# A change to a kernel

A Trainium2 kernel in raw Bass. Each change is traced through the code before it is run; then its result is given, and at the end why.

## The inputs

From the reference program:

~~~python
kernel_name = 'mk_metaformer_d2_conv_nhwc256_r4_5b2418'
~~~

The reference program's inputs, by name, type and shape:

~~~text
x: float32 [8, 56, 56, 64]
L0_conv_W: float32 [64, 64]
L0_ffn_gate_w: float32 [64, 16]
L0_ffn_gate_b: float32 [16]
L0_ffn_w1: float32 [16, 64, 128]
L0_ffn_w2: float32 [16, 64, 128]
L0_ffn_w3: float32 [16, 128, 64]
L1_conv_offset_w: float32 [3, 3, 64, 27]
L1_conv_offset_b: float32 [1, 1, 1, 27]
L1_conv_dcn_weight: float32 [64, 64, 3, 3]
L1_ffn_attention_mask: float32 [8, 1, 1, 1024]
L1_ffn_wr: float32 [64, 1]
L1_ffn_br: float32 [1]
L1_ffn_w1: float32 [64, 256]
L1_ffn_b1: float32 [256]
L1_ffn_w2: float32 [256, 64]
L1_ffn_b2: float32 [64]
~~~

## The kernel

This version passes the check below. Parts that the changes do not touch are left out, as marked.

~~~python
from contextlib import ExitStack
import numpy as np
import concourse.bass as bass
from concourse import mybir
ACT_STEPS = (0, 3, 6)
FFN_CUT = (2, 4)
MIX_SAMPLE, MIX_EVAC, MIX_ADD, MIX_WEIGH = (0, 2, 4, 6), (1, 3, 5), 7, (0, 1, 3, 5, 7)
MOE_SAMPLE, MOE_EVAC, MOE_ADD, MOE_WEIGH = (0, 2, 4, 6), (2, 4, 6), 7, (0, 1, 3, 5, 7)
def metaformer_kernel(nc, x, conv_w, gate_w, gate_b, w1, w2, w3, off_w, off_b, dcn_w, wr, br, f1, fb1, f2, fb2,
                      ident_in, grid_in, rank_in, pick_in, tri_in, bits_in, out):
    f32, f16, i32, u32 = mybir.dt.float32, mybir.dt.float16, mybir.dt.int32, mybir.dt.uint32
    ALU, ACT, AX = mybir.AluOpType, mybir.ActivationFunctionType, mybir.AxisListType
    B, H, W, C = x.shape
    N = H * W
    TP = 2 * W
    T = N // TP
    E, HID = w1.shape[0], w1.shape[2]
    FH = f1.shape[1]
    TAPS = 9
    CT = 4
    CW = CT * TP
    NCH = T // CT
    IW = 392
    JB = 4
    SPB = 2 * JB
    BPH = T // JB
    SPH = SPB * BPH
    SPI = 2 * SPH
    OC = 32
    SIDE = W + 2
    XS = 256.0
    KTOP = int(0.5 * N) - 1
    LNC_EPS, LNT_EPS = 1e-6, 1e-5
# ... lines 34 to 42 left out
    with ctx:
        def sb(name, shape, dt=f32):
            return ctx.enter_context(nc.sbuf_tensor(name, shape, dt))
# ... lines 46 to 75 left out
        fb2r = sb("fb2r", [TP, C])
# ... lines 77 to 80 left out
        descale = sb("descale", [128, NW])
        xin = sb("xin", [TP, T, C])
        xln = sb("xln", [TP, T, C])
        xm = sb("xm", [TP, T, C])
        tmp = sb("tmp", [TP, T, C])
# ... lines 86 to 92 stand in the diff
        xn_hh = sb("xn_hh", [128, N], f16)
        xn_ll = sb("xn_ll", [128, N], f16)
        xf = sb("xf", [128, N], f16)
        dT = xn_hh
        padded = sb("padded", [128, SIDE * SIDE], f16)
# ... lines 98 to 101 left out
        silu = work[:, 0:2 * CW].rearrange("p (q n) -> p q n", q=2)
        hid = work[:, 2 * CW:6 * CW].rearrange("p (q n) -> p q n", q=4)
# ... lines 104 to 113 left out
        om_cm = sb("om_cm", [128, CW])
# ... lines 115 to 124 left out
        share = small_flat[:, 0:2 * CW].rearrange("p (q n) -> p q n", q=2)
        scaled_y = small_flat[:, 2 * CW:4 * CW].rearrange("p (q n) -> p q n", q=2)
        w_all = sb("w_all", [TP, B + 1, T])
        w_img = w_all[:, 1:B + 1, :]
# ... lines 129 to 138 left out
        PS = [ctx.enter_context(nc.psum_tensor(f"PS{i}", [128, 2, 512], f32)) for i in range(4)]
        S = [PS[0][:, 0, :], PS[0][:, 1, :], PS[1][:, 0, :], PS[1][:, 1, :]]
        Y0, Y1, D0, D1 = PS[2][:, 0, :], PS[2][:, 1, :], PS[3][:, 0, :], PS[3][:, 1, :]
        s = {n: ctx.enter_context(nc.semaphore(n)) for n in """
            w_loaded w_staged w_taken amax_done amax_red stage_zero table_zeroed const_done
            x_loaded x1_added centered squared var_done std_done scaled h_cast split_done tr_done tr_cm
            sim_done relu_done sq_act sq_dve mixed xj_ready z_done z_ready y_done
            logits_done sm_shift sm_exp disp_split disp_tr disp_cm
# ... lines 147 to 153 stand in the diff
        V, A, P, GP = nc.vector, nc.scalar, nc.tensor, nc.gpsimd
        block = ctx.enter_context(nc.Block())
        def bc(ap, axis, n):
            v = ap.unsqueeze(axis)
            shape = list(v.shape)
            shape[axis] = n
            return v.to_broadcast(shape)
        def tm_dram(t, k):
            return t[bass.ds(k, 1), :, :].rearrange("a (t p) c -> p (a t) c", p=TP)
# ... lines 163 to 169 left out
        def _(sp):
            x_flat = x.rearrange("b h w c -> b (h w) c")
            def load_x(k):
                sp.dma_start(xin[:, :, :], tm_dram(x_flat, k)).then_inc(s["x_loaded"], 16)
            def write_table(k):
                sp.wait_ge(s["geo_ln"], k + 1)
                for slot, (dy, dx) in enumerate(((1, 1), (1, 0), (0, 1), (0, 0))):
                    tv = table.rearrange("(y x) (s c) -> x y s c", x=SIDE, c=C)
                    for r in range(2):
                        dst = tv[dx:dx + W, dy + r:dy + r + H, slot, :].rearrange("x (t two) c -> x t two c", two=2)[:, :, 0, :]
                        sp.dma_start(dst, xln[r * W:(r + 1) * W, :, :]).then_inc(s["table_written"], 16)
            def store_x3(b):
                sp.wait_ge(s["skip_added"], b + 1)
                sp.dma_start(tm_dram(x3_dram, b), xB[:, :, :]).then_inc(s["x3_stored"], 16)
            def store_yw(f):
                sp.wait_ge(s["yw_done"], f + 1)
                sp.dma_start(tm_dram(yw_dram, f), yw[:, :, :]).then_inc(s["yw_stored"], 16)
            load_x(0)
            sp.wait_ge(s["bias_zero"], 1)
            loads = [(ident[:, :], ident_in), (ident2[0:C, :], ident_in[0:C, 0:C]), (ident2[C:128, :], ident_in[0:C, 0:C]),
# ... lines 190 to 196 left out
                     (fb2r[:, :], fb2.to_broadcast([TP, C]))]
            with nc.allow_non_contiguous_dma(reason="small constants"):
                for dst, src in loads:
                    sp.dma_start(dst, src).then_inc(s["w_loaded"], 16)
            for w, dst in ((w1, stage), (w2, stage2)):
                for h in range(2):
                    sp.dma_start(dst[h * C:(h + 1) * C, 0:E * HID].rearrange("c (e h) -> c e h", e=E),
                                 w.rearrange("e c h -> c e h")).then_inc(s["w_staged"], 16)
            sp.wait_ge(s["w_taken"], 1)
            with nc.allow_non_contiguous_dma(reason="small weights"):
                for h in range(2):
                    r = slice(h * C, (h + 1) * C)
                    for dst, src in ((stage[r, 0:E], gate_w), (stage[r, 768:769], wr), (stage[r, 1024:1024 + FH], f1),
                                     (stage[r, 64:64 + TAPS * OC].rearrange("c (t o) -> c t o", o=OC)[:, :, 0:27],
                                      off_w.rearrange("(t c) o -> c t o", c=C))):
                        sp.dma_start(dst, src).then_inc(s["w_staged"], 16)
# ... lines 213 to 237 left out
            sp.wait_ge(s["x3_stored"], 16 * B)
            sp.wait_ge(s["yw_stored"], 16 * (B + 1))
            for k in range(B):
# ... lines 241 to 243 left out
                sp.dma_start((x1, xin)[q][:, :, :], tm_dram(x3_dram, k)).then_inc(s[f"x3_back{q}"], 16)
                sp.dma_start((tmp, xln)[q][:, :, :], tm_dram(yw_dram, k + 1)).then_inc(s[f"yw_back{q}"], 16)
        @block.gpsimd
        def _(pool):
            for n in range(2):
                pool.wait_ge(s["amax_done"], n + 1)
                a, b = ((0, 2), (2, NW))[n]
                GP.partition_all_reduce(amax_all[:, a:b], amax[:, a:b], 128, bass.bass_isa.ReduceOp.max).then_inc(s["amax_red"], 1)
            def step(cell):
                GP.tensor_tensor(pool_cell[:, cell:cell + 1], pool_cell[:, 0:1], pool_cell[:, 0:1], ALU.add).then_inc(s["pool_step"], 1)
            def gather_tile(b, u, q, first=False):
# ... lines 255 to 258 left out
                GP.tensor_copy(index_now[:, q, :], index[:, bass.ds((u * 2 + q) * TAPS, TAPS)]).then_inc(s["pool_step"], 1)
                pool.wait_ge(s["pool_step"], n + 2)
                step(3 + q)
                for tap in range(TAPS):
                    GP.indirect_dma_start(G[0:TP, q, tap * 4 * C:(tap + 1) * 4 * C], None, table,
                                          bass.IndirectOffsetOnAxis(ap=index_now[:, q, tap:tap + 1], axis=0)).then_inc(gath[q], 16)
# ... lines 265 to 275 left out
        def _(dve):
            red = lambda o, i, op=ALU.add: V.tensor_reduce(o, i, AX.X, op)
# ... lines 278 to 290 left out
            def magnitudes(tensors):
                for col, src in tensors:
                    red(amax[:, col:col + 1], src, ALU.max)
                    red(amin[:, col:col + 1], src, ALU.min)
                dve.drain()
                for col, _src in tensors:
                    V.scalar_tensor_tensor(amax[:, col:col + 1], amin[:, col:col + 1], -1.0, amax[:, col:col + 1], ALU.mult, ALU.max)
# ... lines 298 to 318 left out
            magnitudes([(col, src) for col, _h, _l, src in pieces])
# ... lines 320 to 326 left out
            for col, h, l, src in pieces:
                split_weights(h, l, src, col)
# ... lines 329 to 335 left out
            def weigh(b, t, q, u, piece):
                g = G[0:TP, q, :].rearrange("p (n s c) -> p n s c", n=TAPS, s=4)
                if piece < 3:
# ... lines 339 to 342 left out
                    w = corner_w[:, :, :].rearrange("p n s -> p (n s)")[:, bass.ds(t * (4 * TAPS) + piece * n, n)]
                    V.tensor_tensor(g, g, bc(w, 2, C), ALU.mult)
                else:
                    dve.drain()
                    if piece == 3:
                        V.tensor_tensor(g[:, :, 0:2, :], g[:, :, 0:2, :], g[:, :, 2:4, :], ALU.add)
                    else:
                        V.tensor_tensor(value[:, q, :].rearrange("p (n c) -> p n c", n=TAPS), g[:, :, 0, :], g[:, :, 1, :],
                                        ALU.add).then_inc(s["valued"], 1)
            def sample_add(b, t):
# ... lines 353 to 361 stand in the diff
            def ln_var(squares, q, eps, n):
                dve.wait_ge(s["squared"], n + 1)
                red(st[:, q, 2, :], squares[:, :, :])
                dve.drain()
                V.tensor_scalar(st[:, q, 3, :], st[:, q, 2, :], 1.0 / C, eps, ALU.mult, ALU.add).then_inc(s["var_done"], 1)
            def ln_scale(centered, q, r):
                dve.wait_ge(s["std_done"], r + 1)
                V.reciprocal(st[:, q, 5, :], st[:, q, 4, :])
                dve.drain()
                V.tensor_scalar(st[:, q, 5, :], st[:, q, 5, :], XS, None, ALU.mult)
                dve.drain()
                V.tensor_tensor(tmp[:, :, :], centered[:, :, :], bc(st[:, q, 5, :], 2, C), ALU.mult).then_inc(s["scaled"], 1)
            def split_l(n, half):
                dve.wait_ge(s["h_cast"], n + 1)
                if half is None:
                    V.tensor_tensor(split[:, :, 2 * C:4 * C].rearrange("p t (a c) -> p t a c", a=2), bc(tmp[:, :, :], 2, 2),
                                    split[:, :, 0:2 * C].rearrange("p t (a c) -> p t a c", a=2), ALU.subtract).then_inc(s["split_done"], 1)
# ... lines 379 to 405 stand in the diff
            def mixer_body(g, half_no, tile, nxt):
                for u in range(SPB):
                    if u in DVE_STEPS:
                        dve.wait_ge(s["relu_done"], g + u + 1)
# ... lines 410 to 415 left out
            def mixer(k, back):
# ... lines 417 to 419 left out
                for half in range(2):
                    g0 = k * SPI + half * SPH
                    t0 = half * BPH
                    with dve.Fori(0, BPH // 2) as bb:
                        for v in range(2):
                            j = bb * 2 + v
                            nt = t0 + v + 1
                            nxt = (k - 1, bb * 2 + nt, nt % 2, bb + nt // 2) if back else None
                            mixer_body(g0 + j * SPB, k * 2 + half, (k - 1, j + t0) if back else None, nxt)
                    j = BPH - 1
                    nt = t0 + j + 1
                    mixer_body(g0 + j * SPB, k * 2 + half, (k - 1, t0 + j) if back else None,
                               (k - 1, nt, nt % 2, nt // 2) if back else None)
                    for m in range(2):
                        dve.wait_ge(s["y_done"], k * 4 + half * 2 + m + 1)
                        r = slice(half * 14 + m * 7, half * 14 + m * 7 + 7)
                        V.tensor_tensor(x1[:, r, :], xin[:, r, :], S[m][0:TP, 0:7 * C].rearrange("p (t c) -> p t c", c=C),
                                        ALU.add).then_inc(s["x1_added"], 1)
            def gate(k):
# ... lines 439 to 446 left out
                def rd(o, a, op):
                    red(o, a, op)
                    dve.drain()
                def first_max(oh, top, src):
                    rd(top, src, ALU.max)
                    tt(oh, src, bc(top, 2, E), ALU.is_equal)
                    tt(c, oh, bc(rank[:, :], 1, T), ALU.mult)
                    rd(den, c, ALU.max)
                    tt(oh, c, bc(den, 2, E), ALU.is_equal)
# ... lines 456 to 458 left out
                tt(p, p, bc(gbias[:, :], 1, T), ALU.add)
                rd(m, p, ALU.max)
                V.tensor_tensor(p, p, bc(m, 2, E), ALU.subtract).then_inc(s["sm_shift"], 1)
                dve.wait_ge(s["sm_exp"], k + 1)
                rd(m, p, ALU.add)
                V.reciprocal(r, m)
                dve.drain()
                tt(p, p, bc(r, 2, E), ALU.mult)
                first_max(o1, m1, p)
                V.scalar_tensor_tensor(p, o1, -2.0, p, ALU.mult, ALU.add)
                dve.drain()
                first_max(o2, m2, p)
                tt(den, m1, m2, ALU.add)
                V.reciprocal(r, den)
# ... lines 473 to 475 left out
                tt(o1, o1, bc(m1, 2, E), ALU.mult)
                tt(o2, o2, bc(m2, 2, E), ALU.mult)
                V.scalar_tensor_tensor(disp[:, :, :], o1, 1.0, o2, ALU.mult, ALU.add)
                dve.drain()
                V.tensor_scalar(disp[:, :, :], disp[:, :, :], XS, None, ALU.mult)
# ... lines 481 to 484 left out
            def experts_chunk(k, c, tiles, nexts):
                n0 = k * (NCH * E) + c * E
                p0 = k * (NCH * E // 2) + c * (E // 2)
                def scale_pair(p):
                    dve.wait_ge(s["share_ready"], p0 + p + 1)
                    dve.wait_ge(s["down_done"], p0 + p + 1)
                    V.tensor_tensor(scaled_y[:, p % 2, :], Y0[:, 0:CW], share[:, p % 2, :], ALU.mult).then_inc(s["scaled_done"], 1)
                for e in range(E):
                    dve.wait_ge(s["silu_done"], n0 + e + 1)
                    V.scalar_tensor_tensor(hid[:, e % 4, :], S[2 + e % 2][:, 0:CW], descale[:, MOE2:MOE2 + 1], silu[:, e % 2, :],
# ... lines 495 to 501 left out
                scale_pair(E // 2 - 1)
                dve.wait_ge(s["ytm_done"], k * NCH + c + 1)
                xt = x1[:, :, :].rearrange("p t c -> p (t c)")[:, bass.ds(c * (CT * C), CT * C)].rearrange("p (t c) -> p t c", t=CT)
                y = D1[0:TP, :].rearrange("p (t h c) -> p t h c", t=CT, h=2)
# ... lines 506 to 512 stand in the diff
                V.tensor_tensor(v18(0), om[:, :, 0:18], base, ALU.add)
                dve.drain()
                V.tensor_scalar(v18(0), v18(0), 0.0, float(H + 1), ALU.max, ALU.min)
                dve.drain()
                V.tensor_copy(v18(1).bitcast(i32), v18(0))
                dve.drain()
                V.tensor_copy(v18(2), v18(1).bitcast(i32))
                dve.drain()
                V.tensor_tensor(v18(1), v18(2), v18(0), ALU.is_gt)
                dve.drain()
                V.tensor_tensor(v18(1), v18(2), v18(1), ALU.subtract)
                dve.drain()
# ... lines 525 to 530 stand in the diff
                V.tensor_copy(index[:, :], small[:, 4, 0:T * TAPS])
                dve.drain()
                dve.wait_ge(s["mask_out"], k * 2 + 2)
                m = mask[:, :, :].rearrange("p t n -> p (t n)")
                a0, a1 = small[:, 0, 0:T * TAPS], small[:, 4, 0:T * TAPS]
                V.tensor_tensor(a0, yx(3)[:, :, 0], m, ALU.mult)
                V.tensor_tensor(a1, yx(2)[:, :, 0], m, ALU.mult)
                dve.drain()
                V.tensor_tensor(corner_w[:, :, 0], a0, yx(3)[:, :, 1], ALU.mult)
                V.tensor_tensor(corner_w[:, :, 1], a0, yx(2)[:, :, 1], ALU.mult)
                V.tensor_tensor(corner_w[:, :, 2], a1, yx(3)[:, :, 1], ALU.mult)
                V.tensor_tensor(corner_w[:, :, 3], a1, yx(2)[:, :, 1], ALU.mult)
                if has_back:
                    dve.wait_ge(s["x3_stored"], 16 * k)
                V.tensor_copy(xB[:, :, :], x1[:, :, :])
                dve.drain()
# ... lines 547 to 561 stand in the diff
                bk = 1 if back else 0
                mixer(k, back)
                dve.drain()
                ln_center(xm, x1[:, :, :], 0)
                ln_var(tmp, 0, LNT_EPS, n0)
                ln_scale(xm, 0, r0)
                split_l(n0, 0)
                gate(k)
                def chunk(c, last):
                    tiles = [(k - 1, c * 2 + 14 + i) for i in range(2)] if back else None
                    nexts = [(k - 1, c * 2 + 15, 1, c + 7), None if last else (k - 1, c * 2 + 16, 0, c + 8)] if back else None
                    experts_chunk(k, c, tiles, nexts)
                with dve.Fori(0, NCH - 1) as c:
                    chunk(c, False)
                chunk(NCH - 1, True)
                dve.drain()
                if back:
                    dve.wait_ge(s["table_written"], k * 128)
                ln_center(xln, x1[:, :, :], 0)
                if back:
                    ln_center(xm, xB[:, :, :], 1)
# ... lines 583 to 600 stand in the diff
            image(0, False, True)
# ... lines 602 to 608 stand in the diff
                        weigh(B - 1, u * 2 + q, q, u, piece)
                    sample_add(B - 1, u * 2 + q)
            dve.drain()
            ln_center(xm, xB[:, :, :], 1)
            ln_var(split_f, 1, LNT_EPS, 4 * B - 1)
            ln_scale(xm, 1, 5 * B - 1)
# ... lines 615 to 621 stand in the diff
                dve.drain()
                V.memset(kf[:, 6, :], 0.0).then_inc(s["count_in"], 1)
                dve.wait_ge(s["count_done"], n + 1)
            dve.drain()
            sgn, kth, got, thr, need, zed = (kf[:, i, :] for i in (0, 1, 2, 3, 4, 5))
# ... lines 627 to 632 left out
            V.tensor_scalar(sgn, got, 2.0, -1.0, ALU.mult, ALU.add)
            V.tensor_scalar(kth, got, float(KTOP - (N - KTOP + 1)), float(N - KTOP + 1), ALU.mult, ALU.add)
            dve.drain()
            V.tensor_tensor(key, w_img, bc(sgn, 2, T), ALU.mult)
            with dve.Fori(0, 31) as i:
                bit = bits[:, bass.ds(i, 1)].to_broadcast([TP, B])
# ... lines 639 to 641 left out
                V.tensor_tensor(hit, key, bc(ki[:, 1, :].bitcast(f32), 2, T), ALU.is_ge)
# ... lines 643 to 652 left out
            V.tensor_tensor(sel[:, :, :], w_img, bc(thr, 2, T), ALU.is_gt)
            V.tensor_tensor(eqf, w_img, bc(thr, 2, T), ALU.is_equal)
# ... lines 655 to 657 left out
            V.tensor_scalar(need, D0[0:TP, 0:B], -1.0, float(KTOP), ALU.mult, ALU.add).then_inc(s["tie_in"], 1)
# ... lines 659 to 667 left out
            for sh in (1, 2, 4, 8, 16):
                V.tensor_copy(o[:, :, 0:sh], a[:, :, 0:sh])
                V.tensor_tensor(o[:, :, sh:T], a[:, :, sh:T], a[:, :, 0:T - sh], ALU.add)
                dve.drain()
                a, o = o, a
            V.tensor_tensor(pre, pre, a, ALU.add)
            dve.drain()
            V.tensor_tensor(pre, pre, bc(need, 2, T), ALU.is_lt)
# ... lines 676 to 678 left out
            V.tensor_tensor(sel[:, :, :], sel[:, :, :], pre, ALU.add)
            dve.drain()
            for k in range(B):
# ... lines 682 to 687 left out
                V.tensor_tensor(xv, xv, yv, ALU.add).then_inc(s["fin_ready"], 1)
        @block.scalar
        def _(act):
            def sqrt_round(r, q=0):
                act.wait_ge(s["var_done"], r + 1)
                A.activation(st[:, q, 4, :], st[:, q, 3, :], ACT.Sqrt).then_inc(s["std_done"], 1)
            def square(n, dst, src):
                act.wait_ge(s["centered"], n + 1)
                A.activation(dst[:, :, :], src[:, :, :], ACT.Square).then_inc(s["squared"], 1)
            def cast_h(n, half):
                act.wait_ge(s["scaled"], n + 1)
                if half is None:
                    A.activation(split[:, :, 0:2 * C].rearrange("p t (a c) -> p t a c", a=2), bc(tmp[:, :, :], 2, 2),
                                 ACT.Copy).then_inc(s["h_cast"], 1)
                else:
                    A.activation(split[:, :, half * 2 * C:half * 2 * C + C], tmp[:, :, :], ACT.Copy).then_inc(s["h_cast"], 1)
            def sample_evac(b, t, stage):
                n = b * T + t + 1
                if stage == 0:
                    act.wait_ge(s["val_tr"], n * 2 - 1)
                    A.activation(val_cm[:, 0:4 * TP], D0[:, 0:4 * TP], ACT.Copy).then_inc(s["val_ready"], 1)
                if stage == 1:
                    act.wait_ge(s["val_tr"], n * 2)
                    A.activation(val_cm[:, 4 * TP:5 * TP], D0[:, 0:TP], ACT.Copy).then_inc(s["val_ready"], 1)
                if stage == 2:
                    act.wait_ge(s["conv_done"], n)
                    A.activation(dcn_cm[:, :], D0[:, 128:128 + TP], ACT.Copy).then_inc(s["conv_ready"], 1)
            def stage_sources(par, j0):
                A.activation(xj[:, par, :, :].rearrange("p j c -> p (j c)"),
                             xm[:, :, :].rearrange("p t c -> p (t c)")[:, bass.ds(j0 * C, JB * C)], ACT.Copy).then_inc(s["xj_ready"], 1)
            def relu_step(s_no, u):
                act.wait_ge(s["sim_done"], s_no + 1)
                A.activation(relu[:, u % 2], PS[u % 2][0:TP, :, 0:IW], ACT.Relu).then_inc(s["relu_done"], 1)
            def mixer_body(g, body_no, half_no, tile, first, last, next_sources):
                for u in range(SPB):
                    if u + 1 < SPB or not last:
                        v = (u - 1) % SPB
                        no = body_no + (0 if u else -1)
                        if not (first and u == 0):
# ... lines 727 to 731 left out
                    if u in ACT_STEPS:
                        act.wait_ge(s["relu_done"], g + u + 1)
                        act.wait_ge(s["mixed"], 2 * half_no + g + u + 1)
                        A.activation(sq[:, u % 2], relu[:, u % 2], ACT.Square).then_inc(s["sq_act"], 1)
# ... lines 736 to 740 left out
            def mixer(k, back):
                for half in range(2):
# ... lines 743 to 746 left out
                    def body(j, v, first, last):
                        mixer_body(g0 + j * SPB, hn * BPH + j, hn, (k - 1, j + half * BPH) if back else None, first, last,
# ... lines 749 to 751 left out
                    with act.Fori(1, BPH // 2) as bb:
# ... lines 753 to 756 left out
                    for blk in range(4):
                        r = (blk % 2) * C
                        ins = A.activation(z_cm[:, blk * IW:(blk + 1) * IW], (Y0, Y1)[blk // 2][r:r + C, 0:IW], ACT.Copy,
                                           scale=1.0 / XS ** 4)
                    ins.then_inc(s["z_ready"], 1)
            def experts_chunk(k, c, tiles):
                n0 = k * (NCH * E) + c * E
                p0 = k * (NCH * E // 2) + c * (E // 2)
                for e in range(E):
                    act.wait_ge(s["up_done"], n0 + e + 1)
                    A.activation(silu[:, e % 2, :], S[e % 2][:, 0:CW], ACT.Silu, scale=descale[:, MOE1:MOE1 + 1]).then_inc(s["silu_done"], 1)
                    if tiles and e % 8 in MOE_EVAC:
                        sample_evac(*tiles[e // 8], MOE_EVAC.index(e % 8))
                    if e % 2:
                        act.wait_ge(s["share_done"], p0 + e // 2 + 1)
                        A.activation(share[:, e // 2 % 2, :], Y1[:, 0:CW], ACT.Copy, scale=1.0 / XS).then_inc(s["share_ready"], 1)
            def ffn(f, first=0, end=NCH):
                for c in range(first, end):
                    for m in range(2):
# ... lines 776 to 791 stand in the diff
                mixer(k, back)
                square(n0, tmp, xm)
                sqrt_round(r0)
                cast_h(n0, 0)
                evac_tr(c0, [xn_hl[:, c * CW:(c + 1) * CW] for c in range(NCH)])
                act.wait_ge(s["sm_shift"], k + 1)
                A.activation(small[:, 0, 0:T * E], small[:, 0, 0:T * E], ACT.Exp).then_inc(s["sm_exp"], 1)
                for c in range(NCH):
                    act.wait_ge(s["disp_tr"], k * NCH + c + 1)
                    A.activation(dT[0:2 * E, c * CW:(c + 1) * CW], S[c % 4][0:2 * E, 0:CW], ACT.Copy).then_inc(s["disp_cm"], 1)
                with act.Fori(0, NCH) as c:
# ... lines 803 to 805 left out
                square(n0 + 1, tmp, xln)
                if back:
                    ffn(k - 1, FFN_CUT[0], FFN_CUT[1])
                    square(n0 + 2, split_f, xm)
                    ffn(k - 1, FFN_CUT[1])
                sqrt_round(r0 + 1)
                if back:
                    sqrt_round(r0 + 2, 1)
                cast_h(n0 + 1, 0)
                A.activation(xln[:, :, :], tmp[:, :, :], ACT.Copy, scale=1.0 / XS).then_inc(s["geo_ln"], 1)
                pad_rows = [pad_v[:, 1 + 8 * c:9 + 8 * c, 1:1 + W] for c in range(NCH)]
                evac_tr(c0 + NCH, pad_rows, 0, 4)
                if back:
                    cast_h(n0 + 2, 1)
                evac_tr(c0 + NCH, pad_rows, 4)
                if has_next:
                    square(n0 + 2 + bk, tmp, xm)
                for g in range(2):
                    act.wait_ge(s["om_done"], k * 2 + g + 1)
                    rows = 128 if g == 0 else OC * (NCH - 4)
# ... lines 826 to 833 stand in the diff
                    ps = (Y0, Y1)[g][0:TP, :].rearrange("p (s g o) -> p g s o", s=CT, o=OC)[:, 0:nt]
                    return tiles, ps
                for g in range(2):
                    act.wait_ge(s["om_tr"], k * 2 + g + 1)
                    tiles, ps = taken(g)
                    A.activation(om[:, tiles, :].rearrange("p (g s) o -> p g s o", s=CT), ps, ACT.Copy).then_inc(s["om_taken"], 1)
                xf_chunks = [xf[:, c * CW:(c + 1) * CW] for c in range(NCH)]
                if back:
                    evac_tr(c0 + 2 * NCH, xf_chunks, 0, 3)
                if has_next:
                    cast_h(n0 + 2 + bk, None)
                for g in range(2):
                    tiles, ps = taken(g)
                    A.activation(mask[:, tiles, :].rearrange("p (g s) o -> p g s o", s=CT), ps[:, :, :, 18:27],
                                 ACT.Sigmoid).then_inc(s["mask_out"], 1)
                if back:
                    evac_tr(c0 + 2 * NCH, xf_chunks, 3)
                if has_next:
                    stacks(c0 + (2 + bk) * NCH)
# ... lines 853 to 860 stand in the diff
            with act.Fori(1, B - 1) as k:
                image(k, True, True)
            image(B - 1, True, False)
            ffn(B - 1)
            with act.Fori(0, T) as t:
                for n in range(3):
                    sample_evac(B - 1, t, n)
            square(4 * B - 1, split_f, xm)
            sqrt_round(5 * B - 1, 1)
            cast_h(4 * B - 1, 0)
            evac_tr(B * 6 * NCH - NCH, [xf[:, c * CW:(c + 1) * CW] for c in range(NCH)])
            ffn(B)
            for k in range(B):
                q = k % 2
                act.wait_ge(s["fin_ready"], k + 1)
                act.dma_start(tm_dram(out.rearrange("b h w c -> b (h w) c"), k), (x1, xin)[q][:, :, :]).then_inc(s[f"out_stored{q}"], 16)
# ... lines 877 to 879 left out
        def _(pe):
# ... lines 881 to 883 left out
            def transpose_tile(o, t, col):
                return mm(o, split[:, :, :].rearrange("p t c -> p (t c)")[:, bass.ds(t * (4 * C) + col, 2 * C)], ident16[:, :])
            def transpose_all(n, half=0):
                for c in range(NCH):
                    if c >= 4:
                        pe.wait_ge(s["tr_cm"], n + c - 3)
                    for i in range(CT):
# ... lines 891 to 907 stand in the diff
                if stage == 0:
                    pe.wait_ge(s["valued"], n)
                    for i in range(4):
                        ins = P.transpose(D0[:, i * TP:(i + 1) * TP], value[:, q, i * 128:(i + 1) * 128], ident[0:TP, 0:TP])
                    ins.then_inc(s["val_tr"], 1)
                if stage == 1:
                    pe.wait_ge(s["val_ready"], n * 2 - 1)
                    P.transpose(D0[:, 0:TP], value[:, q, 7 * C:9 * C], ident[0:TP, 0:TP])
                    for i in range(4):
                        h = i % 2
                        ins = mm(D0[h * C:(h + 1) * C, 128:128 + TP], dcn[:, i, :], val_cm[:, i * TP:(i + 1) * TP], i < 2, i == 3)
                    ins.then_inc(s["val_tr"], 1)
# ... lines 920 to 925 left out
            def sims(j, i0, u):
                for b in range(2):
                    i = i0 + (u % 2 * 2 + b) * IW
                    o = PS[u % 2][0:TP, b, 0:IW]
                    mm(o, xn_hh[:, bass.ds(j * TP, TP)], xn_hl[:, i:i + IW], True, False)
                    ins = mm(o, xn_ll[:, bass.ds(j * TP, TP)], xn_hl[:, i:i + IW], False, True)
                ins.then_inc(s["sim_done"], 1)
            def mix(u, par, body_no):
# ... lines 934 to 937 left out
                for b in range(2):
                    ins = mm((Y0, Y1)[u % 2][b * C:(b + 1) * C, 0:IW], xj[:, par, u // 2, :], sq[:, u % 2, b], False, False)
                ins.then_inc(s["mixed"], 1)
            def mixer_body(i0, j0, par, g, body_no, first, last, tile):
                for u in range(SPB):
# ... lines 943 to 949 left out
                    elif not first:
# ... lines 951 to 955 left out
            def mixer(k, back):
                for half in range(2):
# ... lines 958 to 979 left out
                    for m in range(2):
                        for t in range(7):
                            c0 = (m * 7 + t) * TP
                            ins = mm(S[m][0:TP, t * C:(t + 1) * C], z_cm[:, c0:c0 + TP], w_mix[:, :])
                        ins.then_inc(s["y_done"], 1)
            def experts_chunk(k, c, tiles, last):
                n0 = k * (NCH * E) + c * E
                p0 = k * (NCH * E // 2) + c * (E // 2)
                def up(e, c):
                    cols = bass.ds(c * CW, CW)
                    for h, l, o in ((w1h, w1l, S[e % 2]), (w2h, w2l, S[2 + e % 2])):
                        mm(o[:, 0:CW], h[:, e * HID:(e + 1) * HID], xn_hl[:, cols], True, False)
                        ins = mm(o[:, 0:CW], l[:, e * HID:(e + 1) * HID], xn_hl[:, cols], False, True)
                    ins.then_inc(s["up_done"], 1)
                def spread(p, c):
                    mm(Y1[:, 0:CW], pick[:, p * 128:(p + 1) * 128], dT[:, bass.ds(c * CW, CW)]).then_inc(s["share_done"], 1)
                def collect(p):
                    for t in range(CT):
                        ins = P.matmul(D1[0:TP, t * 128:(t + 1) * 128], scaled_y[:, p % 2, t * TP:(t + 1) * TP], ident[:, :],
# ... lines 999 to 1005 left out
                for e in range(E):
                    pe.wait_ge(s["hid_done"], n0 + e + 1)
# ... lines 1008 to 1011 left out
                    if e % 2:
# ... lines 1013 to 1015 left out
                        for b in range(2):
                            f = e - 1 + b
                            ins = mm(Y0[b * C:(b + 1) * C, 0:CW], w3s[:, f, :], hid[:, f % 4, :], True, True)
                        ins.then_inc(s["down_done"], 1)
# ... lines 1020 to 1038 left out
            def ffn(f):
                def up(c):
                    for m in range(2):
                        o = S[(2 * c + m) % 4][:, 0:CW]
                        src = xf[:, c * CW:(c + 1) * CW]
                        mm(o, f1h[:, m * 128:(m + 1) * 128], src, True, False)
                        mm(o, f1l[:, m * 128:(m + 1) * 128], src, False, True).then_inc(s["fup_done"], 1)
                up(0)
                for c in range(NCH):
                    if c >= 1 and c + 1 < NCH:
                        pe.wait_ge(s["gelu_done"], f * (2 * NCH) + 2 * c)
                    if c + 1 < NCH:
                        up(c + 1)
                    pe.wait_ge(s["gelu_done"], f * (2 * NCH) + 2 * c + 2)
                    if c == 4:
                        pe.wait_ge(s["x2_added"], (f + 2) * NCH if not isinstance(f, int) else min(f + 2, B) * NCH)
                    for t in range(CT):
                        col = (c % 2 * CT + t) * C
                        for m in range(2):
                            ins = mm((Y0, Y1, D0, D1)[c // 2][0:TP, col:col + C], hid[:, (2 * c + m) % 4, t * TP:(t + 1) * TP],
                                     f2s[:, m, :], m == 0, m == 1)
                for t in range(T):
                    for w in (wrh, wrl):
                        ins = mm(D1[0:TP, 448 + t:449 + t], xf[:, t * TP:(t + 1) * TP], w[:, 0:1], w is wrh, w is wrl)
                ins.then_inc(s["fdown_done"], 1)
            def image(k, back, has_next):
                n0, tr0 = splits_before(k, back), chunks_before(k, back)
                bk = 1 if back else 0
                mixer(k, back)
                pe.wait_ge(s["split_done"], n0 + 1)
                transpose_all(tr0)
                pe.wait_ge(s["tr_cm"], tr0 + NCH)
                for t in range(T):
                    for w in (gateh, gatel):
                        ins = mm(D0[0:TP, t * E:(t + 1) * E], xn_hl[:, t * TP:(t + 1) * TP], w[:, :], w is gateh, w is gatel)
                ins.then_inc(s["logits_done"], 1)
                pe.wait_ge(s["disp_split"], k + 1)
                for c in range(NCH):
                    if c >= 4:
                        pe.wait_ge(s["disp_cm"], k * NCH + c - 3)
                    for i in range(CT):
                        ins = mm(S[c % 4][0:2 * E, i * TP:(i + 1) * TP], dsplit[:, c * CT + i, :], ident16[:, :])
                    ins.then_inc(s["disp_tr"], 1)
                pe.wait_ge(s["disp_cm"], (k + 1) * NCH)
                experts_chunk(k, 0, START, False)
                def chunk(c, last):
                    experts_chunk(k, c, [(k - 1, c * 2 + 14 + q, q) for q in range(2)] if back else None, last)
                if back:
                    with pe.Fori(0, NCH - 1) as c:
                        chunk(c, False)
                else:
                    chunk(0, False)
                    with pe.Fori(1, NCH - 1) as c:
                        chunk(c, False)
                chunk(NCH - 1, True)
                if back:
                    ffn(k - 1)
                    pe.wait_ge(s["gelu_done"], k * 2 * NCH)
                pe.wait_ge(s["split_done"], n0 + 2)
                transpose_all(tr0 + NCH)
                pe.wait_ge(s["tr_cm"], tr0 + 2 * NCH)
                for g in range(2):
                    nt = 4 if g == 0 else NCH - 4
                    for tap in range(TAPS):
                        for w in (offh, offl):
                            for i in range(nt):
                                y = 8 * (4 * g + i) + tap // 3
                                ins = mm(S[g][i * OC:(i + 1) * OC, 0:CW].rearrange("p (y x) -> p y x", x=W), w[:, tap * OC:(tap + 1) * OC],
# ... lines 1107 to 1113 stand in the diff
                    for i in range(CT):
                        ins = P.transpose((Y0, Y1)[g][0:TP, i * 128:i * 128 + rows], om_c[g][0:rows, i * TP:(i + 1) * TP], ident[0:rows, 0:rows])
                    ins.then_inc(s["om_tr"], 1)
                if back:
                    pe.wait_ge(s["split_done"], n0 + 3)
                    transpose_all(tr0 + 2 * NCH, 1)
                    pe.wait_ge(s["tr_cm"], tr0 + 3 * NCH)
                if has_next:
                    stacks(tr0 + (2 + bk) * NCH, n0 + 2 + bk)
                pe.wait_ge(s["mask_out"], k * 2 + 2)
            pe.wait_ge(s["w_loaded"], 16 * 18)
            pe.wait_ge(s["const_done"], 1)
            stacks(0, 0)
            image(0, False, True)
            with pe.Fori(1, B - 1) as k:
# ... lines 1129 to 1135 stand in the diff
                        sample(B - 1, u * 2 + q, q, n)
            pe.wait_ge(s["split_done"], 4 * B)
            transpose_all(B * 6 * NCH - NCH)
            pe.wait_ge(s["tr_cm"], B * 6 * NCH)
            ffn(B)
# ... lines 1141 to 1144 left out
            with pe.Fori(0, 32) as i:
# ... lines 1146 to 1150 left out
def kernel(**inputs):
# ... lines 1152 to 1156 left out
    B, H, W, C = a["x"].shape
    T, TP, E = H // 2, 2 * W, a["L0_ffn_w1"].shape[0]
# ... lines 1159 to 1183 left out
~~~

## The check

Each version is built for the chip and then run in the instruction-level simulator with its race detector on. The run must end, and the outputs must be finite and agree with the reference within bounds. A version can fail by a data race, a semaphore race, a deadlock, NaN or inf, wrong values, a read of memory that it has not written, or a refusal by the build. The simulator fills memory that was never written with NaN and refuses most reads of bytes that still belong to an earlier tile.

## Change 1, to the kernel above

~~~diff
--- before.py
+++ after.py
@@ -86,7 +86,7 @@
         x1 = sb("x1", [TP, T, C])
         xB = sb("xB", [TP, T, C])
         yw = sb("yw", [TP, T, C])
-        st = sb("st", [TP, 2, 8, T])
+        st = sb("st", [TP, 3, 8, T])
         split = sb("split", [TP, T, 4 * C], f16)
         split_f = split[:, :, 2 * C:4 * C].bitcast(f32)
         xn_hl = sb("xn_hl", [128, N], f16)
@@ -147,7 +147,7 @@
             up_done silu_done hid_done share_done share_ready down_done scaled_done ytm_done x2_added
             geo_ln pad_ready om_done om_ready om_tr om_taken mask_out geo_done xb_copied
             table_written gath0 gath1 cell_done pool_step valued val_tr val_ready conv_done conv_ready dcn_done
-            route_done route_taken fup_done gelu_done fdown_done yw_done skip_added x3_stored yw_stored
+            route_done route_taken fup_done gelu_done fdown_done fout_read yw_done skip_added x3_stored yw_stored
             count_in count_done tie_in tie_done x3_back0 x3_back1 yw_back0 yw_back1 bias_zero fin_ready out_stored0
             out_stored1""".split()}
         gath = (s["gath0"], s["gath1"])
@@ -353,9 +353,10 @@
                 dve.wait_ge(s["dcn_done"], b * T + t + 1)
                 xt = xB[:, :, :].rearrange("p t c -> p (t c)")[:, bass.ds(t * C, C)]
                 V.tensor_tensor(xt, xt, D0[0:TP, 448:448 + C], ALU.add)
-            def ln_center(dst, src, q):
-                red(st[:, q, 0, :], src)
-                dve.drain()
+            def ln_center(dst, src, q, summed=False):
+                if not summed:
+                    red(st[:, q, 0, :], src)
+                    dve.drain()
                 V.tensor_scalar(st[:, q, 1, :], st[:, q, 0, :], 1.0 / C, None, ALU.mult)
                 dve.drain()
                 V.tensor_tensor(dst[:, :, :], src, bc(st[:, q, 1, :], 2, C), ALU.subtract).then_inc(s["centered"], 1)
@@ -379,27 +380,31 @@
                 else:
                     h = half * 2 * C
                     V.tensor_tensor(split[:, :, h + C:h + 2 * C], tmp[:, :, :], split[:, :, h:h + C], ALU.subtract).then_inc(s["split_done"], 1)
-            def mixer_norm(k, r, n, taken):
-                dve.wait_ge(s["x_loaded"], (k + 1) * 16)
-                ln_center(xm, xin[:, :, :], 0)
-                ln_var(tmp, 0, LNC_EPS, n)
+            def nothing(): pass
+            def mixer_norm(k, r, n, taken=None, summed=False, beside=(nothing, nothing)):
+                if not summed:
+                    dve.wait_ge(s["x_loaded"], (k + 1) * 16)
+                ln_center(xm, xin[:, :, :], 2, summed)
+                beside[0]()
+                ln_var(tmp, 2, LNC_EPS, n)
                 dve.wait_ge(s["std_done"], r + 1)
-                V.reciprocal(st[:, 0, 5, :], st[:, 0, 4, :])
-                dve.drain()
-                V.tensor_tensor(st[:, 0, 6, :], st[:, 0, 2, :], st[:, 0, 5, :], ALU.mult)
-                dve.drain()
-                V.tensor_tensor(st[:, 0, 6, :], st[:, 0, 6, :], st[:, 0, 5, :], ALU.mult)
-                dve.drain()
-                V.tensor_scalar(st[:, 0, 3, :], st[:, 0, 6, :], 1e-12, None, ALU.max).then_inc(s["var_done"], 1)
-                V.tensor_tensor(xm[:, :, :], xm[:, :, :], bc(st[:, 0, 5, :], 2, C), ALU.mult)
+                V.reciprocal(st[:, 2, 5, :], st[:, 2, 4, :])
+                dve.drain()
+                V.tensor_tensor(st[:, 2, 6, :], st[:, 2, 2, :], st[:, 2, 5, :], ALU.mult)
+                dve.drain()
+                V.tensor_tensor(st[:, 2, 6, :], st[:, 2, 6, :], st[:, 2, 5, :], ALU.mult)
+                dve.drain()
+                V.tensor_scalar(st[:, 2, 3, :], st[:, 2, 6, :], 1e-12, None, ALU.max).then_inc(s["var_done"], 1)
+                V.tensor_tensor(xm[:, :, :], xm[:, :, :], bc(st[:, 2, 5, :], 2, C), ALU.mult)
                 dve.wait_ge(s["std_done"], r + 2)
-                V.reciprocal(st[:, 0, 7, :], st[:, 0, 4, :])
-                dve.drain()
-                V.tensor_scalar(st[:, 0, 7, :], st[:, 0, 7, :], XS, None, ALU.mult)
+                V.reciprocal(st[:, 2, 7, :], st[:, 2, 4, :])
+                dve.drain()
+                V.tensor_scalar(st[:, 2, 7, :], st[:, 2, 7, :], XS, None, ALU.mult)
                 dve.drain()
                 if taken:
                     dve.wait_ge(s["tr_done"], taken[0])
-                V.tensor_tensor(tmp[:, :, :], xm[:, :, :], bc(st[:, 0, 7, :], 2, C), ALU.mult).then_inc(s["scaled"], 1)
+                V.tensor_tensor(tmp[:, :, :], xm[:, :, :], bc(st[:, 2, 7, :], 2, C), ALU.mult).then_inc(s["scaled"], 1)
+                beside[1]()
                 if taken:
                     dve.wait_ge(s["tr_done"], taken[1])
                 split_l(n, None)
@@ -506,7 +511,7 @@
                 V.tensor_tensor(xt, xt, y[:, :, 0, :], ALU.add)
                 dve.drain()
                 V.tensor_tensor(xt, xt, y[:, :, 1, :], ALU.add).then_inc(s["x2_added"], 1)
-            def geometry(k, has_back):
+            def positions(k):
                 base = grid[:, :, :]
                 v18 = lambda i: small[:, i, :].rearrange("p (t n) -> p t n", t=T)
                 dve.wait_ge(s["om_taken"], k * 2 + 2)
@@ -525,6 +530,8 @@
                 V.tensor_tensor(v18(2), v18(0), v18(1), ALU.subtract)
                 dve.drain()
                 V.tensor_scalar(v18(3), v18(2), -1.0, 1.0, ALU.mult, ALU.add)
+            def corners(k, has_back):
+                dve.drain()
                 yx = lambda i: small[:, i, :].rearrange("p (n two) -> p n two", two=2)
                 V.scalar_tensor_tensor(small[:, 4, 0:T * TAPS], yx(1)[:, :, 0], float(SIDE), yx(1)[:, :, 1], ALU.mult, ALU.add)
                 dve.drain()
@@ -547,15 +554,18 @@
                 V.memset(cnt16[:, :], 0.0).then_inc(s["geo_done"], 1)
             def add_skip():
                 V.scalar_tensor_tensor(xB[:, :, :], tmp[:, :, :], 1.0 / XS, xB[:, :, :], ALU.mult, ALU.add).then_inc(s["skip_added"], 1)
-            def ffn_out(f):
+            def ffn_bias(f):
                 dve.wait_ge(s["fdown_done"], f + 1)
                 w = w_all[:, :, :].rearrange("p b t -> p (b t)")[:, bass.ds(f * T, T)]
                 V.tensor_scalar(w, D1[0:TP, 448:448 + T], descale[0:TP, ROUTE:ROUTE + 1], brc[:, 0:1], ALU.mult, ALU.add)
                 for i, bank in enumerate((Y0, Y1, D0, D1)):
                     t0, t1 = i * 2 * CT, min((i + 1) * 2 * CT, T)
-                    o = yw[:, t0:t1, :]
-                    V.tensor_tensor(o, bank[0:TP, 0:(t1 - t0) * C].rearrange("p (t c) -> p t c", c=C), bc(fb2r[:, :], 1, t1 - t0), ALU.add)
-                dve.drain()
+                    ins = V.tensor_tensor(yw[:, t0:t1, :], bank[0:TP, 0:(t1 - t0) * C].rearrange("p (t c) -> p t c", c=C),
+                                          bc(fb2r[:, :], 1, t1 - t0), ALU.add)
+                ins.then_inc(s["fout_read"], 1)
+            def ffn_weigh(f):
+                dve.drain()
+                w = w_all[:, :, :].rearrange("p b t -> p (b t)")[:, bass.ds(f * T, T)]
                 V.tensor_tensor(yw[:, :, :], yw[:, :, :], bc(w, 2, C), ALU.mult).then_inc(s["yw_done"], 1)
             def image(k, back, has_next):
                 r0, n0, c0 = rounds_before(k, back), splits_before(k, back), chunks_before(k, back)
@@ -583,18 +593,27 @@
                 ln_var(tmp, 0, LNC_EPS, n0 + 1)
                 if back:
                     ln_var(split_f, 1, LNT_EPS, n0 + 2)
+                if has_next:
+                    dve.wait_ge(s["x_loaded"], (k + 2) * 16)
+                    red(st[:, 2, 0, :], xin[:, :, :])
                 ln_scale(xln, 0, r0 + 1)
+                if back:
+                    ffn_bias(k - 1)
                 split_l(n0 + 1, 0)
                 if back:
                     dve.wait_ge(s["geo_ln"], k + 1)
                     ln_scale(xm, 1, r0 + 2)
+                    add_skip()
                     split_l(n0 + 2, 1)
-                    add_skip()
-                    ffn_out(k - 1)
                 if has_next:
                     dve.drain()
-                    mixer_norm(k + 1, r0 + 2 + bk, n0 + 2 + bk, (c0 + 2 * NCH, c0 + (2 + bk) * NCH))
-                geometry(k, back)
+                    mixer_norm(k + 1, r0 + 2 + bk, n0 + 2 + bk, (c0 + 2 * NCH, c0 + (2 + bk) * NCH), True,
+                               (lambda: ffn_weigh(k - 1) if back else None, lambda: positions(k)))
+                else:
+                    if back:
+                        ffn_weigh(k - 1)
+                    positions(k)
+                corners(k, back)
                 if back:
                     dve.wait_ge(s["yw_stored"], 16 * k)
             mixer_norm(0, 0, 0, None)
@@ -602,7 +621,8 @@
             with dve.Fori(1, B - 1) as k:
                 image(k, True, True)
             image(B - 1, True, False)
-            ffn_out(B - 1)
+            ffn_bias(B - 1)
+            ffn_weigh(B - 1)
             with dve.Fori(0, T // 2) as u:
                 for q in range(2):
                     for piece in range(5):
@@ -615,7 +635,8 @@
             split_l(4 * B - 1, 0)
             add_skip()
             dve.wait_ge(s["yw_stored"], 16 * B)
-            ffn_out(B)
+            ffn_bias(B)
+            ffn_weigh(B)
             def count(n, src):
                 with nc.allow_low_precision("counts up to T are exact in float16"):
                     red(cnt16[:, :], src)
@@ -776,16 +797,13 @@
                         act.wait_ge(s["fup_done"], f * (2 * NCH) + 2 * c + m + 1)
                         A.activation(hid[:, (2 * c + m) % 4, :], S[(2 * c + m) % 4][:, 0:CW], ACT.Gelu_apprx_tanh,
                                      bias=fb1c[:, m:m + 1], scale=descale[:, FFN1:FFN1 + 1]).then_inc(s["gelu_done"], 1)
-            def evac_tr(n, dsts, first=0, end=NCH):
+            def evac_tr(n, dsts, first=0, end=None):
                 for i, dst in list(enumerate(dsts))[first:end]:
                     act.wait_ge(s["tr_done"], n + i + 1)
                     A.activation(dst, S[i % 4][:, 0:CW] if len(dst.shape) == 2 else
                                  S[i % 4][:, 0:CW].rearrange("p (y x) -> p y x", x=W), ACT.Copy).then_inc(s["tr_cm"], 1)
             def stacks(c0):
-                with act.Fori(0, NCH) as c:
-                    for i, dst in enumerate((xn_hl, xn_hh, xn_ll)):
-                        act.wait_ge(s["tr_done"], c0 + c * 3 + i + 1)
-                        A.activation(dst[:, bass.ds(c * CW, CW)], S[i][:, 0:CW], ACT.Copy).then_inc(s["tr_cm"], 1)
+                evac_tr(c0, [dst[:, c * CW:(c + 1) * CW] for c in range(NCH) for dst in (xn_hl, xn_hh, xn_ll)])
             def image(k, back, has_next):
                 r0, n0, c0 = rounds_before(k, back), splits_before(k, back), chunks_before(k, back)
                 bk = 1 if back else 0
@@ -826,8 +844,8 @@
                     A.activation(om_c[g][0:rows, :], S[g][0:rows, 0:CW], ACT.Identity, bias=obias[0:rows, 0:1],
                                  scale=descale[0:rows, OFF:OFF + 1]).then_inc(s["om_ready"], 1)
                 if has_next:
-                    sqrt_round(r0 + 2 + bk)
-                    sqrt_round(r0 + 3 + bk)
+                    sqrt_round(r0 + 2 + bk, 2)
+                    sqrt_round(r0 + 3 + bk, 2)
                 def taken(g):
                     nt = 4 if g == 0 else NCH - 4
                     tiles = slice(16 * g, 16 * g + CT * nt)
@@ -853,8 +871,8 @@
             act.wait_ge(s["w_loaded"], 16 * 18)
             act.wait_ge(s["const_done"], 1)
             square(0, tmp, xm)
-            sqrt_round(0)
-            sqrt_round(1)
+            sqrt_round(0, 2)
+            sqrt_round(1, 2)
             cast_h(0, None)
             stacks(0)
             image(0, False, True)
@@ -891,17 +909,14 @@
                         ins = transpose_tile(S[c % 4][:, i * TP:(i + 1) * TP], c * CT + i, half * 2 * C)
                     ins.then_inc(s["tr_done"], 1)
             def stacks(c0, n):
-                def chunk(c, first):
-                    pe.wait_ge(s["split_done"], n + 1)
-                    for i, col in enumerate((C, 0, 2 * C)):
-                        if not first:
-                            pe.wait_ge(s["tr_cm"], c0 + c * 3 + (i - 2))
-                        for m in range(CT):
-                            ins = transpose_tile(S[i][:, m * TP:(m + 1) * TP], c * CT + m, col)
-                        ins.then_inc(s["tr_done"], 1)
-                chunk(0, True)
-                with pe.Fori(1, NCH) as c:
-                    chunk(c, False)
+                pe.wait_ge(s["split_done"], n + 1)
+                for i in range(3 * NCH):
+                    c, col = i // 3, (C, 0, 2 * C)[i % 3]
+                    if i >= 4:
+                        pe.wait_ge(s["tr_cm"], c0 + i - 3)
+                    for m in range(CT):
+                        ins = transpose_tile(S[i % 4][:, m * TP:(m + 1) * TP], c * CT + m, col)
+                    ins.then_inc(s["tr_done"], 1)
                 pe.wait_ge(s["tr_cm"], c0 + 3 * NCH)
             def sample(b, t, q, stage):
                 n = b * T + t + 1
@@ -1107,7 +1122,7 @@
                                          pad_v[:, y:y + 8, tap % 3:tap % 3 + W], tap == 0 and w is offh, tap == TAPS - 1 and w is offl)
                     ins.then_inc(s["om_done"], 1)
                 if back:
-                    pe.wait_ge(s["yw_done"], k)
+                    pe.wait_ge(s["fout_read"], k)
                 for g in range(2):
                     rows = 128 if g == 0 else OC * (NCH - 4)
                     pe.wait_ge(s["om_ready"], k * 2 + g + 1)
@@ -1129,7 +1144,7 @@
                 image(k, True, True)
             image(B - 1, True, False)
             ffn(B - 1)
-            pe.wait_ge(s["yw_done"], B)
+            pe.wait_ge(s["fout_read"], B)
             with pe.Fori(0, T // 2) as u:
                 for q in range(2):
                     for n in range(4):
~~~

### Trace

1. The hunks, in order.
 - `st` grows from 2 to 3 slots.
 - A semaphore `fout_read` is added.
 - `ln_center` gains `summed`, which skips the reduction and its drain.
 - `mixer_norm` moves to `st` slot 2 and gains `beside` callbacks.
 - `geometry` splits into `positions` (writes `small` slots 0 to 3) and `corners`.
 - `ffn_out` splits into `ffn_bias` (reads Y0, Y1, D0, D1; writes `w_all`, `yw`) and `ffn_weigh`.
 - In the DVE `image`: an early `x_loaded` wait and sum; `ffn_bias` before `split_l(n0 + 1, 0)`; `add_skip()` before `split_l(n0 + 2, 1)`; `ffn_weigh` and `positions` inside `mixer_norm`.
 - The DVE tail calls both halves of the FFN output.
 - ACT: `evac_tr` has `end=None`, `stacks` is unrolled, and `sqrt_round` takes slot 2.
 - PE: `stacks` rotates over four S banks, and two `yw_done` waits become `fout_read`.

2. Sizes. IW = 392 and the 7-row blocks fit W = H = 56, N = 3136, TP = 112, T = 28, CW = 448, NCH = 7, C = 64. The new `st` slot costs 8*28*4 = 896 bytes per partition. The total cannot be formed from the printed lines; growth is small.

3. Do the slot numbers agree between DVE and ACT? With back, the DVE raises `var_done` from slot 0 (`n0 + 1`), slot 1 (`n0 + 2`), then slot 2 twice. ACT runs `sqrt_round(r0 + 1)`, `sqrt_round(r0 + 2, 1)`, `sqrt_round(r0 + 3, 2)`, `sqrt_round(r0 + 4, 2)`. Without back, it is slot 0, then slot 2 at r0+2 and r0+3. The prologue uses slot 2 on both sides. The order matches.

4. Is the early sum still there when `ln_center(..., 2, True)` reads it? `red(st[:, 2, 0, :], xin[:, :, :])` is followed by `ln_scale`, which drains, and by the `dve.drain()` before `mixer_norm`. No other call uses slot 2 in between. The value stands.

5. Can the early wait `x_loaded >= (k + 2) * 16` block? `load_x(k+1)` is issued in lines left out. If it came after `write_table(k)` on SP, whose `geo_ln` needs the later `ln_scale`, there would be a cycle. The printed lines do not show that order, so nothing is concluded from it.

6. Semaphore `fout_read`. `ffn_bias(f)` raises it to f+1. PE in `image(k)` waits for k, the count after `ffn_bias(k-1)`; for k = 1 that is 1, and after the loop it waits for B, reached by `ffn_bias(B - 1)`. The increment sits on the last bank read (D1). The Trainium skill, on the TensorE page, calls the VectorE queue strict FIFO, and the VectorE page says that the next op normally starts when the pipe empties, so the earlier reads of Y0, Y1 and D0 lie before it. The weigh step touches only SBUF, so PE no longer needs `yw_done`.

7. Can `ffn_bias(k-1)` hang in its new place? It needs `fdown_done >= k`. PE runs `ffn(k-1)` before it waits for `split_done`, and the ACT gelus precede `sqrt_round(r0 + 1)`, which the DVE has already passed through `std_done`. No wait there depends on a later DVE instruction. The overwrite of `yw` is guarded by `yw_stored >= 16*k` at the end of each earlier image.

8. Can `positions(k)` hang inside `mixer_norm`? It waits for `om_taken >= 2k+2`. ACT takes `om` after the two slot-2 square roots, both already fed; PE makes `om_tr` after `fout_read`, also already raised. None of these needs `split_l(n, None)`. Then `tr_done >= c0 + 3*NCH` needs PE's c = 6 to see three `tr_cm`, which `evac_tr(..., 0, 3)` gives before `cast_h`. That path runs. `corners` opens with a drain, so the last write of slot 3 is covered.

9. The four-bank `stacks`. For i = 4 PE waits `tr_cm >= c0 + 1`, the evacuation of i = 0 from S[0]; for i = 20 it waits c0+17, the evacuation of i = 16, again S[0]. ACT evacuates 21 items in the same order, `S[i % 4]`. The first use of S[2] and S[3] follows the earlier full `tr_cm` wait, and S[0], S[1] were read by ACT before `om_ready`. This agrees.

10. The moved `add_skip()`. The back path now issues:
 `ln_scale(xm, 1, r0 + 2)`, `add_skip()`, `split_l(n0 + 2, 1)`.
 The last instruction of `ln_scale` is `V.tensor_tensor(tmp[:, :, :], centered..., ALU.mult).then_inc(s["scaled"], 1)`. The next DVE instruction is `V.scalar_tensor_tensor(xB[:, :, :], tmp[:, :, :], 1.0 / XS, ...)`. What orders the read of `tmp` after the write?
 The drains in `ln_scale` come before the multiply. `add_skip` itself contains no drain and no wait. The increment of `scaled` is awaited only by ACT in `cast_h`.

11. How was it ordered earlier? `split_l(n0 + 2, 1)` begins with `dve.wait_ge(s["h_cast"], n + 1)`; ACT raises `h_cast` only after `scaled`, so that wait proved the write of `tmp` complete before either reader. The old `add_skip()` stood behind it. The tail call still stands behind `split_l(4 * B - 1, 0)`. In `image` the move took the read in front of the only ordering.

12. Could same-engine program order be enough? The VectorE page of the Trainium skill says that the flush between ops does not make a same-engine read-after-write safe, and reports stale trailing columns when one op reads a tile the previous one just wrote. Step 6 used the FIFO only for reads being finished ahead of a later completion; here the next op needs landed writes, a different claim. The code treats it so elsewhere: `ffn_weigh` drains before reading `yw`, and `corners` drains before reading `small`.

13. When is it met? `image(0, False, True)` skips the back branch. The first trip of `Fori(1, B - 1)`, or `image(B - 1, True, False)`, executes the pair, with identical footprints over `tmp` [112, 28, 64]. The later ACT `square` into `tmp` is ordered behind `add_skip` by its wait on `centered`, which `ln_center` in `mixer_norm` raises after `add_skip`, so that side is closed.

14. Weighing. The waits, slots, counts and banks close, apart from the unseen SP order in step 5. The unordered write and read of `tmp` on the Vector engine is present on every schedule of the back images. The forecast is a data race reported on `tmp` between the multiply in `ln_scale` and `add_skip`, before any comparison of values.

Verdict before the run: it fails with a data race (chance of passing: 7 in 100).

### Result

The version failed with a data race.

~~~text
RaceCondition: Single-core race (core 0)
READ(tmp) without proper synchronization with prior op WRITE(tmp) which is DVE instruction #887, but this READ is only synchronized with DVE instructions through #886.
Prior Instruction I-2032 : DVE TensorTensor out=[dt.float32@tmp_set:[[1792, 112], [1, 1792]]] in=[dt.float32@xm_set:[[1792, 112], [1, 1792]], dt.float32@st_set+364:[[672, 112], [1, 28], [0, 64]]] op=AluOpType.mult  update:S[scaled]++1
Current Instruction I-2033 : DVE TensorScalarPtr out=[dt.float32@xB_set:[[1792, 112], [1, 1792]]] in=[dt.float32@tmp_set:[[1792, 112], [1, 1792]], 0.00390625, dt.float32@xB_set:[[1792, 112], [1, 1792]]] op0=AluOpType.mult reverse0=False op1=AluOpType.add reverse1=False apply_transpose=False is_tensor_scalar_addr=False is_scalar_tensor_tensor=True is_tensor_tensor_scan=False negate_second_output=False  update:S[skip_added]++1
~~~

## Trying a fix

Step 10 found it. DVE instruction #887 (I-2032) is the closing multiply of `ln_scale(xm, 1, r0 + 2)`, writing `tmp`; I-2033 is the moved `add_skip()`, synchronized only through #886. A `dve.drain()` between them orders the read without returning it behind `h_cast`.

~~~diff
--- before.py
+++ after.py
@@ -604,4 +604,5 @@
                     dve.wait_ge(s["geo_ln"], k + 1)
                     ln_scale(xm, 1, r0 + 2)
+                    dve.drain()
                     add_skip()
                     split_l(n0 + 2, 1)
~~~

The drain completes the write of `tmp` before `add_skip()` reads it, in every image with `back`. It waits on no semaphore, changes no count and takes no space. The tail call already stands behind `h_cast`, and `ffn_weigh` and `corners` open with drains. The remaining risk is a fault the race hid, chiefly the early `x_loaded` wait against the left-out order on SP; the other printed waits close, so a pass is likely. Chance of passing: 87 in 100.

The patched version passed the check.

The run confirms that the added `dve.drain()` cures the race, and the early `x_loaded` wait completed in the simulator; the patched version was not run on a chip. It keeps the early `add_skip()`, still ahead of the `h_cast` wait. The tail call needs no drain, since it stands behind `split_l(4 * B - 1, 0)`.

## Why change 1 failed

The deciding rule is on the Trainium skill's VectorE page: on one Vector queue, program order does not make a read after a write safe. Before the change, the `h_cast` wait in `split_l(n0 + 2, 1)` protected the read, because ACT raises `h_cast` only after it has waited for `scaled`.

That page reports stale reads measured on trn2 for consecutive DVE ops, so the hazard exists on a chip. Whether any element of this full-tile pair would be stale there was not run.

The trace in hindsight. The forecast was right, and steps 10 to 12 decided it.

Step 6 leaves out the VectorE page's remark that a next op which is not held starts before the pipe empties; the patched version keeps `fout_read` on the same instruction and passed. A recount agrees with the message's patterns: T * C = 28 * 64 = 1792, and an `st` row is 3 * 8 * 28 = 672 elements.

Step 5 left the SP load order open because those lines are left out. The patched version keeps the early `x_loaded` wait unchanged and completes, so that doubt is settled for the simulator. Step 2 left the space total open; the patched version built and ran.

To carry over. When a Vector instruction is moved ahead of a block that contained a semaphore wait, check whether that wait was what separated it from the preceding Vector write of the buffer it reads; if so, and no other drain or wait still stands between the two, one must be put there.
